# A change to a kernel

A Trainium2 kernel in Tile for eight cores. Each change is traced through the code before it is run; then its result is given, and at the end why.

## The kernel

This version passes the check below.

~~~python
import concourse.bass as bass
from concourse import mybir
from concourse.libnrt import PhysicalAddress, get_dma_mask_from_physical
from concourse.masks import make_identity
from concourse.replica_groups import logical_to_physical_core_id
BF = mybir.dt.bfloat16
F16 = mybir.dt.float16
F32 = mybir.dt.float32
U16 = mybir.dt.uint16
ALU = mybir.AluOpType
ACT = mybir.ActivationFunctionType
AX = mybir.AxisListType
WOFF = 130.0
AOFF = 1536.0
EPS = 1e-5
def input_shard_spec():
    ax = ("core_a", "core_b", "hbm")
    return {
        "x": (None, ax, None),
        "ctx_2048": (None, ax, None),
        "L0_xattn_ssm_kernel": (ax, None),
        "L0_xattn_D": (ax,),
    }
def kernel(tc, ins, outs):
    with tc.sbuf_pool(name="sb", bufs=1) as sb, \
            tc.psum_pool(name="psA", bufs=4) as psA, \
            tc.psum_pool(name="psT", bufs=2) as psT, \
            tc.psum_pool(name="psB", bufs=1) as psB:
        with tc.manual_schedule():
            y, every, col, cc = body(tc, ins, sb, psA, psT, psB)
        finish(tc, outs[0], y, every, col, cc)
def body(tc, ins, sb, psA, psT, psB):
    nc = tc.nc
    V, S, G, T = nc.vector, nc.scalar, nc.gpsimd, nc.tensor
    def st(shape, dt, name):
        return sb.tile(shape, dt, name=name)
    kp = st([1, 2, 384], BF, "kp")
    xr = st([128, 256], BF, "xr")
    kr = st([128, 256], BF, "kr")
    gg = st([128, 4], BF, "gg")
    M = st([128, 2, 256], BF, "M")
    wT = [st([128, 2, 1024], BF, "wgT"), st([128, 2, 1024], BF, "wuT"), st([128, 8, 256], BF, "wdT")]
    wnames = ["L0_ffn_w_gate", "L0_ffn_w_up", "L0_ffn_w_down"]
    ident = st([128, 128], BF, "ident")
    G.dma_start(out=kr[:], in_=ins["ctx_2048"][:, :, :].rearrange("b m l -> m b l"))
    make_identity(nc, ident[:])
    G.dma_start(out=gg[:, 0:1], in_=ins["g_xattn"][:].partition_broadcast(128))
    def load_w(k, hf):
        nc.sync.dma_start_transpose(out=wT[k][:, :, hf * 512:(hf + 1) * 512],
                                    in_=ins[wnames[k]][hf * 512:(hf + 1) * 512, :])
    V.memset(kp[:, :, 0:128], 0.0)
    nc.sync.dma_start(out=kp[0:1, :, 128:384], in_=ins["L0_xattn_ssm_kernel"][:, :].unsqueeze(0))
    nc.sync.dma_start(out=xr[:], in_=ins["x"][:, :, :].rearrange("b m l -> m b l"))
    nc.sync.dma_start(out=gg[:, 2:4], in_=ins["L0_xattn_D"][:].partition_broadcast(128))
    load_w(0, 0)
    kap = kp[:, :, :]
    for h in range(2):
        (nc.sync, G)[h].dma_start(out=M[:, h, :], in_=bass.AP(
            kap.tensor, kap.offset + 128 + 384 * h, [list(kap.ap[0]), [-1, 128], [1, 256]]))
    load_w(0, 1)
    load_w(1, 0)
    load_w(1, 1)
    nc.sync.dma_start_transpose(out=wT[2][:], in_=ins[wnames[2]][:, :])
    identh = st([128, 128], F16, "identh")
    ones = st([128, 128], F32, "ones")
    cst = st([128, 4], F32, "cst")
    onec = st([128, 1], BF, "onec")
    negc = st([128, 1], BF, "negc")
    tg = st([128, 2], F32, "tg")
    wu_ = st([128, 1], F32, "wu_")
    dsc = st([128, 2], F32, "dsc")
    C = st([128, 2, 257], BF, "C")
    Dd = st([128, 2, 128], BF, "Dd")
    wsrc = st([128, 512], BF, "wsrc")
    V.memset(cst[:, 0:1], -0.5)
    V.memset(cst[:, 1:2], -WOFF)
    V.memset(cst[:, 2:3], -AOFF)
    V.memset(cst[:, 3:4], AOFF)
    S.activation(wu_[:], cst[:, 0:1], ACT.Sigmoid)
    V.memset(wsrc[:], 0.0)
    V.memset(negc[:], -WOFF)
    V.memset(onec[:], 1.0)
    V.memset(ones[:], 1.0 / 262144.0)
    V.memset(C[:], -1.0 / 256.0)
    V.memset(C[:, :, 256:257], 1.0 / 256.0)
    misc = psB.tile([128, 512], F32, name="misc")
    def warm(n, cols=128):
        for _ in range(n):
            T.matmul(misc[:, 512 - cols:512], lhsT=wsrc[:, 0:128], rhs=wsrc[:, 0:cols], start=True, stop=True)
    warm(9, 256)
    s6 = st([128, V.BN_STATS_DIM], F32, "s6")
    mv1 = st([128, V.BN_AGGR_DIM], F32, "mv1")
    rs1 = st([128, 1], F32, "rs1")
    rt1 = st([128, 1], F32, "rt1")
    kT = st([128, 2, 128], BF, "kT")
    xTr = st([128, 2, 128], BF, "xTr")
    qT = st([128, 2, 128], BF, "qT")
    qn = st([128, 256], BF, "qn")
    kv = st([128, 2, 2, 8, 8, 8], BF, "kv")
    G.tensor_copy(dsc[:], gg[:, 2:4])
    for hh in range(2):
        G.tensor_scalar(out=Dd[:, hh, :], in0=ident[:], scalar1=dsc[:, hh:hh + 1], scalar2=None, op0=ALU.mult)
    for lb in range(2):
        V.tensor_tensor(out=C[:, lb, lb * 128:(lb + 1) * 128], in0=C[:, lb, lb * 128:(lb + 1) * 128], in1=ident[:], op=ALU.add)
    V.tensor_copy(identh[:], ident[:])
    V.bn_stats(s6[:], xr[:])
    kTp = psT.tile([128, 2, 128], BF, name="tp", tag="tp")
    for s in range(2):
        T.transpose(kTp[:, s, :], kr[:, s * 128:(s + 1) * 128], ident[:])
    xTp = psT.tile([128, 2, 128], BF, name="tp", tag="tp")
    for s in range(2):
        T.transpose(xTp[:, s, :], xr[:, s * 128:(s + 1) * 128], ident[:])
    V.bn_aggr(mv1[:], s6[:])
    S.copy(kT[:], kTp[:])
    S.copy(xTr[:], xTp[:])
    S.activation(tg[:, 0:1], gg[:, 0:1], ACT.Tanh)
    G.tensor_scalar(out=rs1[:], in0=mv1[:, 1:2], scalar1=1.0, scalar2=EPS, op0=ALU.mult, op1=ALU.add)
    G.tensor_tensor(out=rs1[:], in0=rs1[:], in1=cst[:, 0:1], op=ALU.pow)
    G.tensor_tensor(out=rt1[:], in0=rs1[:], in1=tg[:, 0:1], op=ALU.mult)
    warm(6)
    def mk_kv(E, s, h):
        a = kT[:, s, h * 64:(h + 1) * 64].rearrange("p (i b) -> p i b", i=8)
        E.tensor_tensor(
            out=kv[:, s, h], in0=a.unsqueeze(2).to_broadcast([128, 8, 8, 8]),
            in1=a.unsqueeze(1).to_broadcast([128, 8, 8, 8]), op=ALU.mult)
    x1 = psB.tile([128, 257], F32, name="x1")
    mk_kv(V, 0, 0)
    for s in range(2):
        T.matmul(x1[:], lhsT=xTr[:, s, :], rhs=C[:, s, :], start=(s == 0), stop=False)
    mk_kv(V, 0, 1)
    V.tensor_scalar(out=qn[:], in0=xr[:], scalar1=mv1[:, 0:1], scalar2=rt1[:], op0=ALU.subtract, op1=ALU.mult)
    V.tensor_tensor(out=M[:, :, 0:128], in0=M[:, :, 0:128], in1=Dd[:], op=ALU.add)
    mk_kv(V, 1, 0)
    mk_kv(G, 1, 1)
    G.dma_start(out=gg[:, 1:2], in_=ins["g_ffn"][:].partition_broadcast(128))
    every = st([128, 8, 256], BF, "every")
    G.memset(every[:], 0.0)
    P = st([128, 2, 8, 2, 64], BF, "P")
    Y = {}
    warm(7)
    qTp = psT.tile([128, 2, 128], BF, name="tp", tag="tp")
    for s in range(2):
        T.transpose(qTp[:, s, :], qn[:, s * 128:(s + 1) * 128], ident[:])
    for h in range(2):
        Y[0, h] = psA.tile([128, 8, 8, 8], F32, name="Y", tag="Y")
        T.matmul(Y[0, h][:], lhsT=M[:, h, 0:128], rhs=kv[:, 0, h], start=True, stop=True)
    part = st([128, 6], F32, "part")
    junk = st([128, 2048], BF, "junk")
    junk2 = st([128, 256], BF, "junk2")
    wq = [st([128, 2, 1024], BF, "wgq"), st([128, 2, 1024], BF, "wuq"), st([128, 8, 256], BF, "wdq")]
    ws = [st([128, 1], F32, f"ws{k}") for k in range(3)]
    wi = [st([128, 1], F32, f"wi{k}") for k in range(3)]
    wv = [st([128, 2048], BF, f"wv{k}") for k in range(3)]
    wa = st([128, 2048], BF, "wa")
    wflat = [wT[k][:].rearrange("p a b -> p (a b)") for k in range(3)]
    qflat = [wq[k][:].rearrange("p a b -> p (a b)") for k in range(3)]
    def absum(k, hf):
        if k < 2:
            a = wT[k][:, :, hf * 512:(hf + 1) * 512]
        else:
            a = wT[k][:, hf * 4:(hf + 1) * 4, :]
        o = junk[:, hf * 1024:(hf + 1) * 1024].rearrange("p (a b) -> p a b", a=a.shape[1])
        S.activation(o, a, ACT.Abs, accum_out=part[:, 2 * k + hf:2 * k + hf + 1])
    def tot_mm(k, cols=(0, 1)):
        for hf in cols:
            T.matmul(misc[:, k:k + 1], lhsT=ones[:], rhs=part[:, 2 * k + hf:2 * k + hf + 1],
                     start=(hf == cols[0]), stop=(hf == cols[-1]))
    def wscale(k):
        V.tensor_scalar(out=ws[k][:], in0=misc[:, k:k + 1], scalar1=EPS, scalar2=None, op0=ALU.add)
        V.reciprocal(wi[k][:], ws[k][:])
    def round_(k, E=None, lo=0, hi=2048):
        (E or V).tensor_scalar(out=wv[k][:, lo:hi], in0=wflat[k][:, lo:hi], scalar1=wi[k][:], scalar2=WOFF, op0=ALU.mult, op1=ALU.add)
    def clip_(k, E=None, n=None):
        if n is None:
            o, i = qflat[k], wv[k][:]
        else:
            o = wq[k][:, :, n * 512:(n + 1) * 512]
            i = wv[k][:].rearrange("p (a b) -> p a b", a=2)[:, :, n * 512:(n + 1) * 512]
        (E or V).tensor_scalar(out=o, in0=i, scalar1=WOFF - 1, scalar2=WOFF + 1, op0=ALU.max, op1=ALU.min)
    def qmult(lb, h, i0=0, i1=8, src=None):
        q = qT[:, lb, h * 64:(h + 1) * 64].rearrange("p (i b) -> p i b", i=8)[:, i0:i1]
        V.tensor_tensor(out=P[:, lb, i0:i1, h, :].rearrange("p i (j b) -> p i j b", j=8),
                        in0=(src if src is not None else Y[lb, h])[:, i0:i1],
                        in1=q.unsqueeze(2).to_broadcast([128, i1 - i0, 8, 8]), op=ALU.mult)
    def x1_mm(lb, i0=0, i1=8, last=False):
        for i in range(i0, i1):
            T.matmul(x1[:], lhsT=P[:, lb, i].rearrange("p h x -> p (h x)"), rhs=C[:, lb, :],
                     start=False, stop=(last and i == i1 - 1))
    S.copy(qT[:], qTp[:])
    absum(0, 0)
    Yc = st([128, 8, 8, 8], BF, "Yc")
    qmult(0, 0)
    S.copy(Yc[:], Y[0, 1][:])
    for h in range(2):
        Y[1, h] = psA.tile([128, 8, 8, 8], F32, name="Y", tag="Y")
        T.matmul(Y[1, h][:], lhsT=M[:, h, 128:256], rhs=kv[:, 0, h], start=True, stop=False)
        T.matmul(Y[1, h][:], lhsT=M[:, h, 0:128], rhs=kv[:, 1, h], start=False, stop=True)
    absum(0, 1)
    qmult(0, 1, src=Yc[:])
    x1_mm(0)
    qmult(1, 0)
    tot_mm(0)
    qmult(1, 1, 0, 4)
    x1_mm(1, 0, 4)
    qmult(1, 1, 4, 8)
    x1_mm(1, 4, 8, last=True)
    absum(1, 0)
    absum(1, 1)
    wscale(0)
    rs2 = st([128, 1], F32, "rs2")
    ssq = st([128, 1], F32, "ssq")
    mean = st([128, 1], F32, "mean")
    x1s = st([128, 256], F32, "x1s")
    am = st([128, 1], F32, "am")
    am2 = st([128, 1], F32, "am2")
    a2 = st([128, 1], F32, "a2")
    sx = st([128, 1], F32, "sx")
    xq = st([128, 256], F16, "xq")
    xT = st([128, 2, 128], BF, "xT")
    V.tensor_reduce(out=am[:], in_=x1[:, 0:256], axis=AX.X, op=ALU.max, apply_absolute_value=True)
    V.tensor_scalar(out=am2[:], in0=am[:], scalar1=EPS ** 1.5, scalar2=1.0 / 127.0, op0=ALU.max, op1=ALU.mult)
    V.reciprocal(a2[:], am2[:])
    S.activation(junk2[:], x1[:, 0:256], ACT.Square, accum_out=ssq[:])
    S.activation(xq[:], x1[:, 0:256], ACT.Identity, scale=a2[:], bias=cst[:, 3:4])
    round_(0)
    clip_(0)
    tot_mm(1)
    warm(10)
    xqp = psT.tile([128, 2, 128], F16, name="tp", tag="tp")
    for s in range(2):
        T.transpose(xqp[:, s, :], xq[:, s * 128:(s + 1) * 128], identh[:])
    S.activation(xT[:], xqp[:], ACT.Identity, bias=cst[:, 2:3])
    warm(3)
    G.tensor_scalar(out=rs2[:], in0=ssq[:], scalar1=1.0 / 256.0, scalar2=EPS, op0=ALU.mult, op1=ALU.add)
    G.tensor_tensor(out=rs2[:], in0=rs2[:], in1=cst[:, 0:1], op=ALU.pow)
    wscale(1)
    round_(1)
    fg = st([128, 1], F32, "fg")
    fu = st([128, 1], F32, "fu")
    fi = st([128, 1], F32, "fi")
    cu = st([128, 1], F32, "cu")
    bg = st([128, 1], F32, "bg")
    G.tensor_tensor(out=sx[:], in0=am2[:], in1=rs2[:], op=ALU.mult)
    G.tensor_tensor(out=fg[:], in0=sx[:], in1=ws[0][:], op=ALU.mult)
    for c in range(2):
        T.matmul(misc[:, 3:4], lhsT=xT[:, c, :], rhs=negc[:], start=(c == 0), stop=(c == 1))
    S.activation(bg[:], misc[:, 3:4], ACT.Identity, scale=fg[:])
    S.copy(cu[:], misc[:, 3:4])
    G.tensor_tensor(out=fu[:], in0=sx[:], in1=ws[1][:], op=ALU.mult)
    h = st([128, 2, 512], F32, "h")
    sig = st([128, 2, 512], F32, "sig")
    gps, ups = [], []
    def ffn_mm(k, n, lst):
        p = psA.tile([128, 512], F32, name="Y", tag="Y")
        for c in range(2):
            T.matmul(p[:], lhsT=xT[:, c, :], rhs=wq[k][:, c, n * 512:(n + 1) * 512], start=(c == 0), stop=(c == 1))
        lst.append(p)
    ffn_mm(0, 0, gps)
    ffn_mm(0, 1, gps)
    S.activation(sig[:, 0, :], gps[0][:], ACT.Sigmoid, bias=bg[:], scale=fg[:])
    clip_(1, n=0)
    clip_(1, n=1)
    S.activation(sig[:, 1, :], gps[1][:], ACT.Sigmoid, bias=bg[:], scale=fg[:])
    ffn_mm(1, 0, ups)
    V.tensor_scalar(out=wa[:].bitcast(U16), in0=wflat[2].bitcast(U16), scalar1=0x7FFF, scalar2=None, op0=ALU.bitwise_and)
    for k in range(16):
        T.matmul(misc[:, 4:5], lhsT=wa[:, k * 128:(k + 1) * 128], rhs=onec[:], start=(k == 0), stop=(k == 15))
    S.copy(part[:, 4:5], misc[:, 4:5])
    tot_mm(2, (0,))
    ffn_mm(1, 1, ups)
    hm = st([128, 2], F32, "hm")
    hA = st([128, 1], F32, "hA")
    hs = st([128, 1], F32, "hs")
    ah = st([128, 1], F32, "ah")
    fl = st([128, 1], F32, "fl")
    V.reciprocal(fi[:], fu[:])
    for n in range(2):
        V.scalar_tensor_tensor(out=h[:, n, :], in0=ups[n][:], scalar=cu[:], in1=sig[:, n, :], op0=ALU.add, op1=ALU.mult)
        if n == 0:
            wscale(2)
            round_(2, G, 0, 1024)
            round_(2, G, 1024, 2048)
        V.tensor_reduce(out=hm[:, n:n + 1], in_=h[:, n, :], axis=AX.X, op=ALU.max, apply_absolute_value=True)
        if n == 0:
            V.tensor_scalar(out=fl[:], in0=fi[:], scalar1=EPS, scalar2=hm[:, 0:1], op0=ALU.mult, op1=ALU.max)
            V.tensor_scalar(out=hA[:], in0=fl[:], scalar1=1.0 / 127.0, scalar2=None, op0=ALU.mult)
    S.activation(tg[:, 1:2], gg[:, 1:2], ACT.Tanh)
    S.copy(mean[:], x1[:, 256:257])
    S.activation(x1s[:], x1[:, 0:256], ACT.Identity, bias=mean[:])
    V.scalar_tensor_tensor(out=hs[:], in0=hm[:, 1:2], scalar=1.0 / 127.0, in1=hA[:], op0=ALU.mult, op1=ALU.max)
    V.reciprocal(ah[:], hs[:])
    for hf in range(2):
        S.activation(qflat[2][:, hf * 1024:(hf + 1) * 1024], wv[2][:, hf * 1024:(hf + 1) * 1024], ACT.Sign, bias=cst[:, 1:2])
    col = tc.collective(replica_groups=[list(range(8))], shared_outs=[every[:]], sems=1)
    cc = col.__enter__()
    c1 = st([128, 1], F32, "c1")
    c2 = st([128, 1], F32, "c2")
    c3 = st([128, 1], F32, "c3")
    G.tensor_tensor(out=c1[:], in0=fu[:], in1=ws[2][:], op=ALU.mult)
    G.tensor_tensor(out=c2[:], in0=c1[:], in1=tg[:, 1:2], op=ALU.mult)
    G.tensor_tensor(out=c3[:], in0=c2[:], in1=hs[:], op=ALU.mult)
    hq = st([128, 8, 128], F16, "hq")
    hT = st([128, 8, 128], BF, "hT")
    dn = psB.tile([128, 257], F32, name="x1")[:, 0:256]
    V.tensor_scalar(out=hq[:, 0:4, :].rearrange("p a b -> p (a b)"), in0=h[:, 0, :], scalar1=ah[:], scalar2=AOFF,
                    op0=ALU.mult, op1=ALU.add)
    V.tensor_scalar(out=hq[:, 4:8, :].rearrange("p a b -> p (a b)"), in0=h[:, 1, :], scalar1=ah[:], scalar2=AOFF,
                    op0=ALU.mult, op1=ALU.add)
    warm(30)
    for n in range(2):
        hp = psT.tile([128, 4, 128], F16, name="tp", tag="tp")
        for k in range(4):
            T.transpose(hp[:, k, :], hq[:, n * 4 + k, :], identh[:])
        V.tensor_scalar(out=hT[:, n * 4:(n + 1) * 4, :], in0=hp[:], scalar1=AOFF, scalar2=None, op0=ALU.subtract)
    for c in range(8):
        T.matmul(dn, lhsT=hT[:, c, :], rhs=wq[2][:, c, :], start=(c == 0), stop=(c == 7))
    y = st([128, 256], BF, "y")[:]
    V.scalar_tensor_tensor(out=y, in0=dn, scalar=c3[:], in1=x1s[:], op0=ALU.mult, op1=ALU.add)
    return y, every, col, cc
def finish(tc, out, y, every, col, cc):
    nc = tc.nc
    ov = out[:, :, :].rearrange("b (r m) l -> m b r l", r=8)
    (recv,) = cc.sems
    for arm in tc.SwitchCoreId([mybir.EngineType.Pool], n=128):
        me = arm.logical % 8
        cores = [PhysicalAddress.from_phys(logical_to_physical_core_id(arm.logical - me + r, 0), node_id=0)
                 for r in range(8)]
        masks = [get_dma_mask_from_physical(p.phys, cores[0].phys) for p in cores]
        cc.remote_dma(every[:, me, :], y, remote_sem=recv, pid=cores[0].pnc, routing_id=cores[0].rid,
                      dma_engine_mask=masks[me])
        if me == 0:
            cc.wait_inc(recv, sum(bin(m).count("1") for m in masks), acquire=[every[:]])
    col.__exit__(None, None, None)
    nc.gpsimd.dma_start(out=ov, in_=every[:])
~~~

## The check

Each version is built for the chip and then run in the instruction-level simulator with its race detector on. The run must end, and the outputs must be finite and agree with the reference within bounds. A version can fail by a data race, a semaphore race, a deadlock, NaN or inf, wrong values, a read of memory that it has not written, or a refusal by the build. The simulator fills memory that was never written with NaN and refuses most reads of bytes that still belong to an earlier tile. Tile gives a tile its slot at its first write; tiles of one tag take their slots in the order in which the code first writes them, while other ready work may be reordered; a deadlock over slots is found when the kernel is built.

## Change 1, to the kernel above

~~~diff
--- before.py
+++ after.py
@@ -42,7 +42,7 @@
     wT = [st([128, 2, 1024], BF, "wgT"), st([128, 2, 1024], BF, "wuT"), st([128, 8, 256], BF, "wdT")]
     wnames = ["L0_ffn_w_gate", "L0_ffn_w_up", "L0_ffn_w_down"]
     ident = st([128, 128], BF, "ident")
-    G.dma_start(out=kr[:], in_=ins["ctx_2048"][:, :, :].rearrange("b m l -> m b l"))
+    G.dma_start(out=xr[:], in_=ins["x"][:, :, :].rearrange("b m l -> m b l"))
     make_identity(nc, ident[:])
     G.dma_start(out=gg[:, 0:1], in_=ins["g_xattn"][:].partition_broadcast(128))
     def load_w(k, hf):
@@ -50,20 +50,16 @@
                                     in_=ins[wnames[k]][hf * 512:(hf + 1) * 512, :])
     V.memset(kp[:, :, 0:128], 0.0)
     nc.sync.dma_start(out=kp[0:1, :, 128:384], in_=ins["L0_xattn_ssm_kernel"][:, :].unsqueeze(0))
-    nc.sync.dma_start(out=xr[:], in_=ins["x"][:, :, :].rearrange("b m l -> m b l"))
+    nc.sync.dma_start(out=kr[:], in_=ins["ctx_2048"][:, :, :].rearrange("b m l -> m b l"))
     nc.sync.dma_start(out=gg[:, 2:4], in_=ins["L0_xattn_D"][:].partition_broadcast(128))
     load_w(0, 0)
-    kap = kp[:, :, :]
-    for h in range(2):
-        (nc.sync, G)[h].dma_start(out=M[:, h, :], in_=bass.AP(
-            kap.tensor, kap.offset + 128 + 384 * h, [list(kap.ap[0]), [-1, 128], [1, 256]]))
     load_w(0, 1)
     load_w(1, 0)
     load_w(1, 1)
     nc.sync.dma_start_transpose(out=wT[2][:], in_=ins[wnames[2]][:, :])
     identh = st([128, 128], F16, "identh")
     ones = st([128, 128], F32, "ones")
-    cst = st([128, 4], F32, "cst")
+    cst = st([128, 5], F32, "cst")
     onec = st([128, 1], BF, "onec")
     negc = st([128, 1], BF, "negc")
     tg = st([128, 2], F32, "tg")
@@ -76,7 +72,12 @@
     V.memset(cst[:, 1:2], -WOFF)
     V.memset(cst[:, 2:3], -AOFF)
     V.memset(cst[:, 3:4], AOFF)
+    V.memset(cst[:, 4:5], WOFF)
     S.activation(wu_[:], cst[:, 0:1], ACT.Sigmoid)
+    kap = kp[:, :, :]
+    for h in range(2):
+        (S, G)[h].dma_start(out=M[:, h, :], in_=bass.AP(
+            kap.tensor, kap.offset + 128 + 384 * h, [list(kap.ap[0]), [-1, 128], [1, 256]]))
     V.memset(wsrc[:], 0.0)
     V.memset(negc[:], -WOFF)
     V.memset(onec[:], 1.0)
@@ -97,13 +98,12 @@
     qT = st([128, 2, 128], BF, "qT")
     qn = st([128, 256], BF, "qn")
     kv = st([128, 2, 2, 8, 8, 8], BF, "kv")
-    G.tensor_copy(dsc[:], gg[:, 2:4])
-    for hh in range(2):
-        G.tensor_scalar(out=Dd[:, hh, :], in0=ident[:], scalar1=dsc[:, hh:hh + 1], scalar2=None, op0=ALU.mult)
+    S.copy(dsc[:], gg[:, 2:4])
     for lb in range(2):
         V.tensor_tensor(out=C[:, lb, lb * 128:(lb + 1) * 128], in0=C[:, lb, lb * 128:(lb + 1) * 128], in1=ident[:], op=ALU.add)
     V.tensor_copy(identh[:], ident[:])
     V.bn_stats(s6[:], xr[:])
+    V.tensor_scalar(out=Dd[:, 0, :], in0=ident[:], scalar1=dsc[:, 0:1], scalar2=None, op0=ALU.mult)
     kTp = psT.tile([128, 2, 128], BF, name="tp", tag="tp")
     for s in range(2):
         T.transpose(kTp[:, s, :], kr[:, s * 128:(s + 1) * 128], ident[:])
@@ -111,11 +111,11 @@
     for s in range(2):
         T.transpose(xTp[:, s, :], xr[:, s * 128:(s + 1) * 128], ident[:])
     V.bn_aggr(mv1[:], s6[:])
+    V.tensor_scalar(out=Dd[:, 1, :], in0=ident[:], scalar1=dsc[:, 1:2], scalar2=None, op0=ALU.mult)
     S.copy(kT[:], kTp[:])
     S.copy(xTr[:], xTp[:])
     S.activation(tg[:, 0:1], gg[:, 0:1], ACT.Tanh)
-    G.tensor_scalar(out=rs1[:], in0=mv1[:, 1:2], scalar1=1.0, scalar2=EPS, op0=ALU.mult, op1=ALU.add)
-    G.tensor_tensor(out=rs1[:], in0=rs1[:], in1=cst[:, 0:1], op=ALU.pow)
+    G.scalar_tensor_tensor(out=rs1[:], in0=mv1[:, 1:2], scalar=EPS, in1=cst[:, 0:1], op0=ALU.add, op1=ALU.pow)
     G.tensor_tensor(out=rt1[:], in0=rs1[:], in1=tg[:, 0:1], op=ALU.mult)
     warm(6)
     def mk_kv(E, s, h):
@@ -161,12 +161,11 @@
             a = wT[k][:, hf * 4:(hf + 1) * 4, :]
         o = junk[:, hf * 1024:(hf + 1) * 1024].rearrange("p (a b) -> p a b", a=a.shape[1])
         S.activation(o, a, ACT.Abs, accum_out=part[:, 2 * k + hf:2 * k + hf + 1])
-    def tot_mm(k, cols=(0, 1)):
-        for hf in cols:
-            T.matmul(misc[:, k:k + 1], lhsT=ones[:], rhs=part[:, 2 * k + hf:2 * k + hf + 1],
-                     start=(hf == cols[0]), stop=(hf == cols[-1]))
+    def tot_mm(k):
+        T.matmul(misc[:, 2 * k:2 * k + 2], lhsT=ones[:], rhs=part[:, 2 * k:2 * k + 2], start=True, stop=True)
     def wscale(k):
-        V.tensor_scalar(out=ws[k][:], in0=misc[:, k:k + 1], scalar1=EPS, scalar2=None, op0=ALU.add)
+        V.tensor_scalar(out=ws[k][:], in0=misc[:, 2 * k:2 * k + 1], scalar1=EPS, scalar2=None, op0=ALU.add)
+        V.tensor_scalar(out=ws[k][:], in0=misc[:, 2 * k + 1:2 * k + 2], scalar1=ws[k][:], scalar2=None, op0=ALU.add)
         V.reciprocal(wi[k][:], ws[k][:])
     def round_(k, E=None, lo=0, hi=2048):
         (E or V).tensor_scalar(out=wv[k][:, lo:hi], in0=wflat[k][:, lo:hi], scalar1=wi[k][:], scalar2=WOFF, op0=ALU.mult, op1=ALU.add)
@@ -186,27 +185,27 @@
         for i in range(i0, i1):
             T.matmul(x1[:], lhsT=P[:, lb, i].rearrange("p h x -> p (h x)"), rhs=C[:, lb, :],
                      start=False, stop=(last and i == i1 - 1))
-    S.copy(qT[:], qTp[:])
     absum(0, 0)
-    Yc = st([128, 8, 8, 8], BF, "Yc")
+    V.tensor_copy(qT[:], qTp[:])
     qmult(0, 0)
-    S.copy(Yc[:], Y[0, 1][:])
     for h in range(2):
         Y[1, h] = psA.tile([128, 8, 8, 8], F32, name="Y", tag="Y")
         T.matmul(Y[1, h][:], lhsT=M[:, h, 128:256], rhs=kv[:, 0, h], start=True, stop=False)
         T.matmul(Y[1, h][:], lhsT=M[:, h, 0:128], rhs=kv[:, 1, h], start=False, stop=True)
     absum(0, 1)
-    qmult(0, 1, src=Yc[:])
+    qmult(0, 1)
     x1_mm(0)
     qmult(1, 0)
+    absum(1, 0)
     tot_mm(0)
+    wscale(0)
     qmult(1, 1, 0, 4)
+    round_(0, G, 0, 1024)
     x1_mm(1, 0, 4)
     qmult(1, 1, 4, 8)
+    round_(0, G, 1024, 2048)
     x1_mm(1, 4, 8, last=True)
-    absum(1, 0)
     absum(1, 1)
-    wscale(0)
     rs2 = st([128, 1], F32, "rs2")
     ssq = st([128, 1], F32, "ssq")
     mean = st([128, 1], F32, "mean")
@@ -221,16 +220,16 @@
     V.tensor_scalar(out=am2[:], in0=am[:], scalar1=EPS ** 1.5, scalar2=1.0 / 127.0, op0=ALU.max, op1=ALU.mult)
     V.reciprocal(a2[:], am2[:])
     S.activation(junk2[:], x1[:, 0:256], ACT.Square, accum_out=ssq[:])
-    S.activation(xq[:], x1[:, 0:256], ACT.Identity, scale=a2[:], bias=cst[:, 3:4])
-    round_(0)
-    clip_(0)
+    V.tensor_scalar(out=xq[:], in0=x1[:, 0:256], scalar1=a2[:], scalar2=AOFF, op0=ALU.mult, op1=ALU.add)
+    clip_(0, n=0)
     tot_mm(1)
-    warm(10)
+    warm(6)
     xqp = psT.tile([128, 2, 128], F16, name="tp", tag="tp")
     for s in range(2):
         T.transpose(xqp[:, s, :], xq[:, s * 128:(s + 1) * 128], identh[:])
     S.activation(xT[:], xqp[:], ACT.Identity, bias=cst[:, 2:3])
     warm(3)
+    clip_(0, n=1)
     G.tensor_scalar(out=rs2[:], in0=ssq[:], scalar1=1.0 / 256.0, scalar2=EPS, op0=ALU.mult, op1=ALU.add)
     G.tensor_tensor(out=rs2[:], in0=rs2[:], in1=cst[:, 0:1], op=ALU.pow)
     wscale(1)
@@ -243,9 +242,9 @@
     G.tensor_tensor(out=sx[:], in0=am2[:], in1=rs2[:], op=ALU.mult)
     G.tensor_tensor(out=fg[:], in0=sx[:], in1=ws[0][:], op=ALU.mult)
     for c in range(2):
-        T.matmul(misc[:, 3:4], lhsT=xT[:, c, :], rhs=negc[:], start=(c == 0), stop=(c == 1))
-    S.activation(bg[:], misc[:, 3:4], ACT.Identity, scale=fg[:])
-    S.copy(cu[:], misc[:, 3:4])
+        T.matmul(misc[:, 8:9], lhsT=xT[:, c, :], rhs=negc[:], start=(c == 0), stop=(c == 1))
+    S.activation(bg[:], misc[:, 8:9], ACT.Identity, scale=fg[:])
+    S.copy(cu[:], misc[:, 8:9])
     G.tensor_tensor(out=fu[:], in0=sx[:], in1=ws[1][:], op=ALU.mult)
     h = st([128, 2, 512], F32, "h")
     sig = st([128, 2, 512], F32, "sig")
@@ -264,9 +263,9 @@
     ffn_mm(1, 0, ups)
     V.tensor_scalar(out=wa[:].bitcast(U16), in0=wflat[2].bitcast(U16), scalar1=0x7FFF, scalar2=None, op0=ALU.bitwise_and)
     for k in range(16):
-        T.matmul(misc[:, 4:5], lhsT=wa[:, k * 128:(k + 1) * 128], rhs=onec[:], start=(k == 0), stop=(k == 15))
-    S.copy(part[:, 4:5], misc[:, 4:5])
-    tot_mm(2, (0,))
+        T.matmul(misc[:, 6 + k // 8:7 + k // 8], lhsT=wa[:, k * 128:(k + 1) * 128], rhs=onec[:], start=(k % 8 == 0), stop=(k % 8 == 7))
+    S.copy(part[:, 4:6], misc[:, 6:8])
+    tot_mm(2)
     ffn_mm(1, 1, ups)
     hm = st([128, 2], F32, "hm")
     hA = st([128, 1], F32, "hA")
@@ -279,7 +278,7 @@
         if n == 0:
             wscale(2)
             round_(2, G, 0, 1024)
-            round_(2, G, 1024, 2048)
+            S.activation(wv[2][:, 1024:2048], wflat[2][:, 1024:2048], ACT.Identity, scale=wi[2][:], bias=cst[:, 4:5])
         V.tensor_reduce(out=hm[:, n:n + 1], in_=h[:, n, :], axis=AX.X, op=ALU.max, apply_absolute_value=True)
         if n == 0:
             V.tensor_scalar(out=fl[:], in0=fi[:], scalar1=EPS, scalar2=hm[:, 0:1], op0=ALU.mult, op1=ALU.max)
@@ -331,4 +330,4 @@
         if me == 0:
             cc.wait_inc(recv, sum(bin(m).count("1") for m in masks), acquire=[every[:]])
     col.__exit__(None, None, None)
-    nc.gpsimd.dma_start(out=ov, in_=every[:])
+    nc.sync.dma_start(out=ov, in_=every[:])
~~~

### Trace

1. The hunks in order.
- `xr` now loads on the Pool queue and `kr` on the sync queue (swapped).
- The two `M` loads move after the `cst` memsets; half 0 moves from sync to ScalarE.
- `cst` grows from 4 to 5 columns; column 4 is set to `WOFF`.
- `dsc` moves from G to S; the `Dd` halves move from G to V.
- `rs1` becomes one G `scalar_tensor_tensor`.
- `tot_mm` becomes one two-column matmul into `misc[:, 2k:2k+2]`; `wscale` adds the two columns.
- `qT` copy moves to V; `Yc` disappears; `absum(1, 0)` and `wscale(0)` move earlier; `round_(0)` moves to G in two halves.
- `xq` moves from S to V; `clip_(0)` splits by n; `warm(10)` becomes 6.
- The `negc` product moves from `misc` column 3 to 8.
- The `wa` sums use columns 6 and 7.
- The upper half of `round_(2)` moves to S.
- The output DMA moves from G to sync.

2. Loads. Does moving `kr` and the output to sync demand a cast? The Trainium skill's DMA page ties casting to SWDGE, so a float32 `ctx_2048` or output would be refused. The old `nc.sync.dma_start(out=xr[:], in_=ins["x"]...)` went into a BF tile on sync, so `x` is bf16; the kernel and `L0_xattn_D` likewise. For `ctx_2048` and `outs[0]` no printed line gives the dtype. The uniform BF inputs and `y = st([128, 256], BF, "y")` suggest bf16. This stays a small residue.

3. `M`. The source is `kp`, row 0, offset `128 + 384*h`, step -1 over 128 and 1 over 256. For h=0, element (p, j) reads 128-p+j: lowest 1 (p=127, j=0), highest 383. For h=1: 385 to 767 of 768. In bounds. Writers of `kp` are the V memset and the sync load, both written before the DMA. The S queue holds only `wu_` ahead of it, which needs `cst[:, 0:1]`. `M` is first read by V's `Dd` add and T's `Y` matmuls, later. No cycle forms.

4. `Dd`. `S.copy(dsc[:], gg[:, 2:4])` waits for the sync load and stands before V's first `scalar1=dsc[:, 0:1]`. Could V and S wait on each other? S before that point needs only `cst` and `kp`, both V memsets far earlier. `Dd[:, 1, :]` is also written before the `M` add. The pointer scalar is F32, and it starts on partition 0, as do the other operands. Closed.

5. `rs1`: `op0=ALU.add` with EPS, then `op1=ALU.pow` with `cst[:, 0:1]` = -0.5, giving (var+EPS)^-0.5, as before. All operands are SBUF, so the no-PSUM rule for GpSimd holds. Is the instruction form legal on GpSimd? The Trainium skill does not say; pow and add both already run on G in separate instructions. This remains a build risk.

6. `tot_mm` and `wscale`. For k=0: `part[:, 0:2]` is written by `absum(0, 0)` and `absum(0, 1)`, output `misc[:, 0:2]`. Then `ws = misc0 + EPS`, `ws = misc1 + ws`. The second instruction reads its scalar from the bytes it overwrites; each partition has one element, and Tile orders the read after the first write. k=1 uses columns 2:4 and `part[:, 2:4]`, k=2 uses 4:6 and `part[:, 4:6]`. Column 8 is for `negc`, 6 and 7 for `wa`, `warm` uses 384:512 or 256:512. No overlap.

7. Does a `start=True` in the same bank break an open group? The PSUM page of the Trainium skill says first_mm clears bits over the whole 2 KiB bank, not data. The `wa` loop: k=0 starts column 6, k=7 ends it; k=8 starts column 7 and clears column 6's bits after that group is finished; k=15 ends it. Nothing else on T stands inside that loop. The `negc` pair c=0, 1 is adjacent on T too. Every `tot_mm` is a single matmul. The x1 group is in another bank (`x1` is its own tile), so `tot_mm(0)` in the middle of it does no harm.

8. The sum for k=2: chunk k of `wa` with `onec` gives per-column sums, eight chunks per output column. `S.copy(part[:, 4:6], misc[:, 6:8])` carries both, and the `ones` matmul scales each by 1/262144; `wscale(2)` adds them. The same mean as before, with both `part` columns written.

9. Middle ordering. T: Y[1,h], `x1_mm(0)`, `tot_mm(0)`, `x1_mm(1, 0, 4)`. V: qT, qmult(0,0), qmult(0,1), qmult(1,0), `wscale(0)`, qmult(1,1). `wscale(0)` needs `tot_mm(0)`, which needs S's two absums and, through T's order, earlier products of V and G. S's absums need the weight loads. No backward wait. `qmult(0, 1)` now reads `Y[0, 1]` in PSUM as F32, one PSUM input with SBUF `q`: legal on V.

10. Slots. `Y` has 4: Y00, Y01, Y10, Y11 fill them; gps and ups reuse them after the V products, which all stand earlier in V's order. `tp` has 2: kTp, xTp, then qTp after `S.copy(kT...)`, xqp after `S.copy(xTr...)`, then hp after V's qT copy and S's xT read. `x1` at `dn` follows the S reads of `mean` and `x1s`. No slot cycle.

11. Rounding. G writes `wv[0][:, 0:1024]` and `[1024:2048]`; `clip_(0, n=0)` reads 0:512 and 1024:1536, so it waits for both. n=1 reads the rest, 512:1024 and 1536:2048, before `ffn_mm(0, 1)`. At 130, bf16 has step 1, so the store still rounds to integers. `xq` on V forms x1*a2+1536 into F16, also step 1 there; same formula as before.

12. `x1` bank: V reduce, S Square, then V `xq`. Two engines in one bank would collide, but Tile serializes same-bank pairs; S reaches Square after `absum(1, 1)`, which needs only a weight load and `part`. No deadlock.

13. Upper half of `round_(2)` on S: `scale=wi[2]`, `bias=cst[:, 4:5]`, which V memset to 130. In S order it follows `sig` and the `part` copy, and precedes Sign, which reads `wv[2]`. `wscale(2)` needs the earlier `part` copy, not this one. Halves are disjoint from G's. Closed.

14. Final DMA. Writers of `every` on core 0 are the G memset and the remote DMAs; Pool waits `recv` with `acquire=[every[:]]`. Does sync run ahead? The old Pool DMA had program order behind that wait; sync needs a semaphore. The acquire names `every[:]` as an access of a Pool instruction, and Tile derives cross-engine semaphores from tracked accesses, the DMA being traced after the switch and `col.__exit__`. How the switch exports that dependency is not printed. For arms with me≠0 no wait occurs, but no core writes their `every`, since all target `cores[0]`; the memset suffices.

15. Weighing: no certain fault. The riskiest new access is sync reading `every`, closed by `acquire=[every[:]]`; behind it stand the G `scalar_tensor_tensor` and the unprinted dtypes. The forecast is a pass.

Verdict before the run: it passes the check (chance of passing: 80 in 100).

### Result

The version was refused by the build.

~~~text
ValueError: I-193: Engine Pool is invalid for TensorScalarPtr instruction. Must be DVE. A scalar_tensor_tensor runs only on the Vector engine (DVE), and the compiler refuses the program. Use nc.vector.scalar_tensor_tensor
~~~

## Trying a fix

Step 5 already found this place: it names the merged `rs1` instruction and leaves its form on GpSimd as a build risk. The message's "Engine Pool is invalid for TensorScalarPtr" and "Must be DVE" are that `G.scalar_tensor_tensor` line, the only `scalar_tensor_tensor` issued on `G`; the others stand on `V`.

~~~diff
--- before.py
+++ after.py
@@ -116,5 +116,6 @@
     S.copy(xTr[:], xTp[:])
     S.activation(tg[:, 0:1], gg[:, 0:1], ACT.Tanh)
-    G.scalar_tensor_tensor(out=rs1[:], in0=mv1[:, 1:2], scalar=EPS, in1=cst[:, 0:1], op0=ALU.add, op1=ALU.pow)
+    G.tensor_scalar(out=rs1[:], in0=mv1[:, 1:2], scalar1=1.0, scalar2=EPS, op0=ALU.mult, op1=ALU.add)
+    G.tensor_tensor(out=rs1[:], in0=rs1[:], in1=cst[:, 0:1], op=ALU.pow)
     G.tensor_tensor(out=rt1[:], in0=rs1[:], in1=tg[:, 0:1], op=ALU.mult)
     warm(6)
~~~

The two restored lines passed in the kernel before the change and compute the same (var + EPS) to the power -0.5 on the same engine, so no `scalar_tensor_tensor` is left on Pool. They bring no new tile. The refusal may have hidden a later fault: the output load on sync, the dtype of `ctx_2048`, or the new queue orders. That risk is moderate, and a pass is the likelier result. Chance of passing: 80 in 100.

The patched version passed the check.

The run confirms that the two restored Pool lines remove the refusal and that no second fault shows in the check; the patched version was not run on a chip. The patch cures the fault for the check. It gives up one part of the change, the merged `rs1` instruction, and adds one Pool instruction. The "output load" that the try names is the output store, `nc.sync.dma_start(out=ov, in_=every[:])`. The other hunks passed together, so none is proven alone. No other place needs mending.

## Why change 1 failed

The deciding rule comes from the build's message: a `scalar_tensor_tensor` runs only on the Vector engine, whatever its operations, shapes and memories. Before the change, `rs1` was formed on Pool by a `tensor_scalar` and a `tensor_tensor`, both of which the build accepts there, and every `scalar_tensor_tensor` stood on `V`.

On a chip. The build refuses this version, so no program exists and nothing reaches a chip.

The trace in hindsight. Step 5 left the deciding point open. It asked the right question, "Is the instruction form legal on GpSimd?", answered only with "pow and add both already run on G in separate instructions", and rightly kept a build risk. That shows that the operations are accepted, not the three-operand form that joins them. Step 15 ranked this risk behind the output DMA and forecast a pass, although this instruction alone makes the build refuse the program. The printed code gave a hint: every `scalar_tensor_tensor` of the first version is on `V`. The hint is no proof; knowing the builder's engine rule decides it.

Step 14 wrote "Pool waits `recv` with `acquire=[every[:]]`". By default `cc.wait_inc` executes nothing and holds no engine; later accesses of `every` on that core wait for the count, so the sync DMA waits by itself. The conclusion holds, the reason does not. The same step said that "For arms with me≠0 no wait occurs". The DMA stands after the join, so on every core it waits for the largest count over the arms, and the join pads the other arms up to that count; the slip is harmless here.

Step 4 called `cst` and `kp` "both V memsets", but columns 128 to 383 of `kp` come from a sync DMA; that load does not wait for `Dd`, so the step's conclusion stands.

The dtypes that step 2 left as a residue, and the dependency that step 14 could not see in print, did no harm: the patched version keeps both moves to the sync queue and passed.

To carry over. When a change fuses a `tensor_scalar` and a `tensor_tensor` on GpSimd into one `scalar_tensor_tensor`, check that the fused instruction itself is allowed on that engine; that its two operations run there separately settles nothing, and the build accepts it only on the Vector engine.
